# A change to a kernel

A Trainium2 kernel in raw Bass. Each change is traced through the code before it is run; then its result is given, and at the end why.

## The inputs

From the reference program:

~~~python
kernel_name = 'mk_adj_preln_d1_adj_r2_7d6f76'
_drawn_inputs = setup_inputs
def setup_inputs(seed: int=0):
    np.random.seed(seed)
    _w = jnp.asarray
    def _rec_inputs():
        import jax
        import jax.numpy as jnp
        _gk = jax.random.key(seed)
        x = -0.0005963 + 1.001 * jax.random.normal(jax.random.fold_in(_gk, 1), (64, 128, 384), jnp.float32)
        _a = jax.random.bernoulli(jax.random.fold_in(_gk, 2), 0.03125, (64, 128, 128))
        adj = _a
        return (x, adj)
    x, adj = _rec_inputs()
    def _L0_gnn_setup():
        import jax, jax.numpy as jnp
        import numpy as np
        ATT_HEAD = 12
        IN_DIM = 384
        OUT_DIM = IN_DIM // ATT_HEAD
        LEAKY_ALPHA = 0.2
        B, N = (8, 256)
        key = jax.random.key(seed)
        ks = jax.random.split(key, 8)
        feat_in = jax.random.normal(ks[0], (B, N, IN_DIM), dtype=jnp.float32)
        adj = jax.random.randint(ks[1], (B, N, N), 0, 2) > 0
        lim_W = float(np.sqrt(6.0 / (IN_DIM + OUT_DIM)))
        W = jax.random.uniform(ks[2], (ATT_HEAD, IN_DIM, OUT_DIM), minval=-lim_W, maxval=lim_W, dtype=jnp.float32)
        b = jnp.zeros((OUT_DIM,), dtype=jnp.float32)
        lim_w = float(np.sqrt(6.0 / (OUT_DIM + 1)))
        w_src = jax.random.uniform(ks[3], (ATT_HEAD, OUT_DIM, 1), minval=-lim_w, maxval=lim_w, dtype=jnp.float32)
        w_dst = jax.random.uniform(ks[4], (ATT_HEAD, OUT_DIM, 1), minval=-lim_w, maxval=lim_w, dtype=jnp.float32)
        std_H = float(np.sqrt(2.0 / (IN_DIM + IN_DIM)))
        H_w = jax.random.normal(ks[5], (IN_DIM, IN_DIM), dtype=jnp.float32) * std_H
        H_b = jax.random.normal(ks[6], (IN_DIM,), dtype=jnp.float32) * 0.01
        return {'feat_in': feat_in, 'adj': adj, 'W': W, 'b': b, 'w_src': w_src, 'w_dst': w_dst, 'H_w': H_w, 'H_b': H_b}
    _L0_gnn_all = _L0_gnn_setup()
    _L0_gnn_in = {k: v for k, v in _L0_gnn_all.items() if k in ('W', 'b', 'w_src', 'w_dst', 'H_w', 'H_b')}
    del _L0_gnn_all
    return {'x': x, 'adj': adj, 'L0_gnn_W': _L0_gnn_in['W'], 'L0_gnn_b': _L0_gnn_in['b'], 'L0_gnn_w_src': _L0_gnn_in['w_src'], 'L0_gnn_w_dst': _L0_gnn_in['w_dst'], 'L0_gnn_H_w': _L0_gnn_in['H_w'], 'L0_gnn_H_b': _L0_gnn_in['H_b']}
def setup_inputs(seed=0):
    import zlib
    import numpy as np
    out = dict(_drawn_inputs(seed))
    spreads = {'L0_gnn_b': (0.0, 0.1)}
    factors = {'L0_gnn_w_src': 3.24, 'L0_gnn_H_b': 34.149}
    for name, (base, spread) in spreads.items():
        noise = np.random.default_rng([zlib.crc32(name.encode()), seed]).standard_normal(out[name].shape)
        drawn = base * np.exp(spread * noise) if base else spread * noise
        out[name] = jnp.asarray(drawn.astype(out[name].dtype))
    for name, factor in factors.items():
        out[name] = (out[name] * factor).astype(out[name].dtype)
    return out
~~~

## The kernel

This version passes the check below. Parts that the changes do not touch are left out, as marked.

~~~python
from contextlib import ExitStack
import concourse.bass as bass
from concourse import mybir
F32 = mybir.dt.float32
BF16 = mybir.dt.bfloat16
F16 = mybir.dt.float16
ALU = mybir.AluOpType
ACT = mybir.ActivationFunctionType
AX = mybir.AxisListType
P = 128
NB = 64
D = 384
H = 12
E = D // H
KC = D // P
DG = 4
GB = 2
RING = 8
GR = RING // GB
LAG = 4
AHEAD = 3
FIRST = LAG + 1
EPS = 1e-5
LEAKY = 0.2
UG = 3
UNITS = H // UG
BF = 4
SLOTS = 9
NK = 4 * H
EXW = NK + 1
W_, Q_, R_, U_ = (slice(i * H, (i + 1) * H) for i in range(4))
WS = 64.0
CAP = 1e13
DEG = -200.0
def build(nc, x, adjT, W, b_heads, w_src, w_dst, HwT, H_b, out):
    with ExitStack() as ctx:
        def sb(name, shape, dt=F32):
            return ctx.enter_context(nc.sbuf_tensor(name, shape, dt))
        def bank(name):
            return ctx.enter_context(nc.psum_tensor(name, [P, 512], F32))
        def sem(name):
            return ctx.enter_context(nc.semaphore(name))
        W_sb = sb("W_sb", [P, 2, KC, D])
        W_hi = sb("W_hi", [P, 2, KC, D], F16)
        W_lo = sb("W_lo", [P, 2, KC, D], F16)
        ident = sb("ident", [P, P])
        ident_bf = sb("ident_bf", [P, P], BF16)
        ones_bf = sb("ones_bf", [P, P], BF16)
        deg_bf = sb("deg_bf", [P, 1], BF16)
        head_rows = sb("head_rows", [P, UG])
        minus_half = sb("minus_half", [P, 1])
        minus_one = sb("minus_one", [P, 1])
        dst_cols = sb("dst_cols", [P, KC * H])
        src_cols = sb("src_cols", [P, KC * H])
        proj = sb("proj", [P, KC, NK])
        BW = NK + D
        bias = sb("bias", [P, NK + BF])
        bias_rest = sb("bias_rest", [P, NK + BF])
        bias_part = sb("bias_part", [P, 3, NK + BF], BF16)
        bias_tab = sb("bias_tab", [P, BW], BF16)
        b1 = sb("b1", [P, D])
        dst_w = sb("dst_w", [P, KC])
        src_w = sb("src_w", [P, KC])
        warm = sb("warm", [P, 1])
        dst_row = sb("dst_row", [1, D])
        D_row = sb("D_row", [1, H])
# ... lines 67 to 77 left out
        hT_hi = sb("hT_hi", [P, 2, D], F16)
# ... lines 79 to 81 left out
        gate = sb("gate", [P, RING, D])
# ... lines 83 to 91 left out
        ind12 = sb("ind12", [P, GB * H], BF16)
        vtab = sb("vtab", [P, GB * P], BF16)
        rtab = sb("rtab", [P, GB * P], BF16)
        vT = sb("vT", [P, 2, UG, GB * P], BF16)
        rT = sb("rT", [P, 2, GB * P], BF16)
        ps_T = bank("ps_T")
        ps_hv = [bank("ps_hv0"), bank("ps_hv1")]
        ps_g = bank("ps_g")
        ps_m = bank("ps_m")
        ps_X = [bank("ps_X0"), bank("ps_X1")]
        ps_o = bank("ps_o")
        vT0 = vT[:, 0, 0:2, :].rearrange("p a i -> p (a i)")[:, 0:D]
        deg_ps = ps_m[:, P:P + GB * P]
        tab_ps = deg_ps.bitcast(BF16)
        pool_passed = sem("pool_passed")
# ... lines 107 to 113 left out
        rows_here = sem("rows_here")
        b_here = sem("b_here")
        proj_here = sem("proj_here")
        biases_here = sem("biases_here")
        zeroed = sem("zeroed")
        idents = sem("idents")
        const_step = sem("const_step")
        consts = sem("consts")
        bias_parts_step = sem("bias_parts_step")
        bias_parts = sem("bias_parts")
        b1_ready = sem("b1_ready")
        parts_ready = sem("parts_ready")
        rtab_ready = sem("rtab_ready")
        fb_ready = sem("fb_ready")
        bn_done = sem("bn_done")
        stats_done = sem("stats_done")
        pool_step = sem("pool_step")
        norm_ready = sem("norm_ready")
        h_ready = sem("h_ready")
        xh_ready = sem("xh_ready")
        hT_made = sem("hT_made")
        hi_ready = sem("hi_ready")
        lo_ready = sem("lo_ready")
# ... lines 137 to 140 left out
        gate_made = sem("gate_made")
        gate_ready = sem("gate_ready")
        thT_made = sem("thT_made")
        thT_ready = sem("thT_ready")
# ... lines 145 to 154 left out
        tab_ready = sem("tab_ready")
        tabT_made = sem("tabT_made")
        tabT_ready = sem("tabT_ready")
        X_made = sem("X_made")
# ... lines 159 to 166 left out
        def need(eng, s, value):
            if not isinstance(value, int):
                assert value.min_val > 0
            if not isinstance(value, int) or value > 0:
                eng.wait_ge(s, value)
        def settle(eng, passed):
            eng.sem_inc(passed, 1)
        def live(n):
            return not isinstance(n, int) or 0 <= n < NB
        def every_slot(eng, slot, ahead={}):
            turns = (NB - AHEAD - FIRST) // RING
            for k in range(-AHEAD, RING + FIRST):
                if k in ahead:
                    ahead[k]()
                slot(0, k)
            with eng.Fori(1, turns) as it:
                for k in range(FIRST, RING + FIRST):
                    slot(it, k)
            for k in range(FIRST, NB + LAG + 1 - turns * RING):
                slot(turns, k)
        def table(t):
            return t[:, :].rearrange("p (c s) -> p c s", s=32)[:, :, 0:UG * SLOTS]\
                .rearrange("p c (m s) -> p c m s", m=UG)
        def one(p, kd, count):
            return parts[:, p, kd, :].rearrange("p (c m o) -> p c m o", m=UG, o=1)\
                .broadcast_to((P, GB * UNITS, UG, count))
        def many(kd, count):
            return parts[:, 0:count, kd, :].rearrange("p s (c m) -> p c m s", m=UG)
# ... lines 195 to 197 left out
        NQ = NB // DG
        block = ctx.enter_context(nc.Block())
        @block.sync
        def _(sp):
            def load(q, par, n):
                need(sp, xh_ready, n - RING)
                if not isinstance(q, int):
                    settle(sp, sp_passed)
                need(sp, adj_cast, (q - 1) * (DG // GB))
                if not isinstance(q, int):
                    settle(sp, sp_passed)
                g = slice(par * DG, par * DG + DG)
                sp.dma_start(x_in[:, g, :], x_v[q]).then_inc(x_here[par], 16)
                sp.dma_start(adj_in[:, g, :], a_v[q]).then_inc(adj_here[par], 16)
            def store(q, par, n):
                sp.wait_ge(o_ready, n)
                settle(sp, sp_passed)
                g = slice(par * DG, par * DG + DG)
                sp.dma_start(o_v[q], o_sb[:, g, :]).then_inc(stored[par], 16)
            sp.dma_start(x_in[:, 0:1, :], x_v[0][:, 0:1, :]).then_inc(first_x_here, 16)
            sp.dma_start(W_sb[:, 0], W.rearrange("(c p) d -> p c d", p=P)).then_inc(W_here, 16)
            sp.dma_start(x_in[:, 1:DG, :], x_v[0][:, 1:DG, :]).then_inc(x_here[0], 16)
            sp.dma_start(W_sb[:, 1], HwT.rearrange("(c p) d -> p c d", p=P)).then_inc(H_here, 16)
            for w_here, w in ((dst_w, w_dst), (src_w, w_src)):
                sp.dma_start(w_here[:, :], w.rearrange("(c m) e o -> (m e) (c o)", c=KC),
                             allow_slow_non_contiguous=True).then_inc(proj_here, 16)
            sp.dma_start(adj_in[:, 0:DG, :], a_v[0]).then_inc(adj_here[0], 16)
            sp.dma_start(b1[:, :], b_heads.rearrange("(o d) -> o d", o=1).broadcast_to((P, D))).then_inc(b_here, 16)
            load(1, 1, 2 * DG)
            sp.wait_ge(bias_parts, 1)
            sp.dma_start(bias_tab[0:3, 0:NK], bias_part[0:1, :, 0:NK]).then_inc(biases_here, 16)
            for p in range(3):
                sp.dma_start(bias_tab[p:p + 1, NK:BW], bias_part[0:D // BF, p, NK:NK + BF])\
                    .then_inc(biases_here, 16)
            load(2, 0, 3 * DG)
            load(3, 1, 4 * DG)
            with sp.Fori(0, NQ // 2 - 2) as it:
                for par in range(2):
                    store(it * 2 + par, par, (it * 2 + par + 1) * DG)
                    load(it * 2 + par + 4, par, (it * 2 + par + 5) * DG)
            for q in range(NQ - 4, NQ):
                store(q, q % 2, (q + 1) * DG)
            for par in range(2):
                sp.wait_ge(stored[par], 16 * (NQ // 2))
        @block.gpsimd
        def _(pool):
            pool.memset(minus_half[:, :], -0.5).then_inc(const_step, 1)
            pool.memset(ident[:, :], 0.0).then_inc(const_step, 1)
            pool.wait_ge(const_step, 2)
            pool.affine_select(out=ident[:, :], in_=ident[:, :], compare_op=ALU.not_equal, fill=1.0, base=0,
                               pattern=[[-1, P]], channel_multiplier=1).then_inc(idents, 1)
            pool.wait_ge(idents, 1)
            pool.tensor_copy(ident_bf[:, :], ident[:, :]).then_inc(idents, 1)
            def add_one():
                pool.wait_ge(b_here, 16)
                pool.tensor_scalar(b1[:, :], b1[:, :], 1.0, None, ALU.add).then_inc(b1_ready, 1)
                pool.wait_ge(b1_ready, 1)
            def slot(it, k):
                n = it * RING + k
                n1, n2, n3 = n + 1, n + 2, n + 3
                r2, r3 = (k + 2) % RING, (k + 3) % RING
                if live(n - 1):
                    rl = (k - 1) % RING
                    pool.wait_ge(ex_ready, n)
                    need(pool, o_made, (n - RING) * UNITS)
                    settle(pool, pool_passed)
                    pool.tensor_scalar(uhv[:, rl, E:H * (E + 1):E + 1], ex[:, rl, U_], WS, 0.0, ALU.mult,
                                       ALU.add).then_inc(ucol_ready, 1)
                if k % GB == 0 and live(n - GB):
                    tables(it * GR + k // GB - 1, (k // GB - 1) % GR)
                if live(n3):
                    pool.wait_ge(stats_done, n3 + 1)
                    need(pool, h_ready, n3 + 1 - RING)
                    settle(pool, pool_passed)
                    pool.tensor_scalar(veps[:, r3, :], mv[:, r3, 1:2], EPS, None, ALU.add).then_inc(pool_step, 1)
                    pool.wait_ge(pool_step, n3 * 2 + 1)
                    pool.tensor_tensor(rstd[:, r3, :], veps[:, r3, :], minus_half[:, :], ALU.pow)\
                        .then_inc(pool_step, 1)
                    pool.wait_ge(pool_step, n3 * 2 + 2)
                    settle(pool, pool_passed)
                    pool.tensor_scalar(nbias[:, r3, :], mv[:, r3, 0:1], rstd[:, r3, :], -1.0, ALU.mult,
                                       ALU.mult).then_inc(norm_ready, 1)
                if k % GB == GB - 1 and live(n1):
                    q, par = it * GR + (k + 1) // GB, (k + 1) // GB % GR
                    g = slice(par * GB, par * GB + GB)
                    pool.wait_ge(adj_here[(k + 1) // DG % 2], (it + (k + 1) // RING + 1) * 16)
                    need(pool, adj_ready, q + 1 - GR)
                    need(pool, sd_made, (q + 1 - GR) * GB)
                    settle(pool, pool_passed)
                    pool.tensor_copy(adj_bf[:, g, :], adj_in[:, g, :]).then_inc(adj_cast, 1)
                if live(n - LAG):
                    m, pm = n - LAG, (k - LAG) % 2
                    pool.wait_ge(f_ready, m + 1)
                    pool.tensor_tensor(f1[:, pm, :], f1[:, pm, :], b1[:, :], ALU.add).then_inc(fb_ready, 1)
                if live(n2):
                    pool.wait_ge(h_ready, n2 + 1)
                    need(pool, o_ready, n2 + 1 - RING)
                    pool.tensor_tensor(xh[:, r2, :], x_in[:, r2, :], h[:, r2, :], ALU.add).then_inc(xh_ready, 1)
            def tables(q, par):
                g = slice(par * GB, par * GB + GB)
                exg = ex[:, g, 0:3 * H].rearrange("p b (k a) -> p k b a", k=3)
                def kinds(t):
                    return t.rearrange("p k (b a) -> p k b a", b=GB)
                steps = [q * 4]
                def step(ins):
                    ins.then_inc(tab_step, 1)
                    steps[0] = steps[0] + 1
                    pool.wait_ge(tab_step, steps[0])
                    settle(pool, pool_passed)
                pool.wait_ge(r_ready, q + 1)
                need(pool, tabT_made, q)
                need(pool, rtab_ready, q)
                settle(pool, pool_passed)
                for kd in range(3):
                    last = pool.tensor_copy(kinds(parts[:, 0])[:, kd], exg[:, kd])
                step(last)
                for kd in range(3):
                    last = pool.tensor_tensor(kinds(rest)[:, kd], exg[:, kd], kinds(parts[:, 0])[:, kd],
                                              ALU.subtract)
                step(last)
                step(pool.tensor_copy(parts[:, 1], rest[:, :, :]))
                pool.tensor_copy(ind12[:, :].rearrange("p (b a) -> p b a", b=GB),
                                 ex[:, g, NK:NK + 1].broadcast_to((P, GB, H)))
                step(pool.tensor_tensor(parts[:, 2], rest[:, :, :], parts[:, 1], ALU.subtract))
                pool.sem_inc(parts_ready, 1)
                V = table(vtab)
                W, Q = range(2)
                pool.tensor_copy(V[:, :, :, 0:3], one(0, W, 3))
                pool.tensor_copy(V[:, :, :, 3:5], one(1, W, 2))
                pool.tensor_copy(V[:, :, :, 5:6], one(2, W, 1))
                pool.tensor_copy(V[:, :, :, 6:9], many(Q, 3)).then_inc(tab_ready, 1)
            every_slot(pool, slot, {2: add_one})
        @block.scalar
        def _(act):
            def slot(it, k):
                n = it * RING + k
                n1, n2, m = n + 1, n + 2, n - LAG
                r0, r2 = k % RING, (k + 2) % RING
                if live(n):
                    act.wait_ge(hv_made, n + 1)
                    need(act, thT_made, n - 1)
                    act.activation(th[:, k % 2, :], ps_hv[k % 2][:, 0:D], ACT.Tanh, scale=1.0 / WS)\
                        .then_inc(th_ready, 1)
                if live(n1):
                    act.wait_ge(hT_made, n1 + 1)
                    need(act, gate_made, n1 - 1)
                    act.copy(hT_hi[:, (k + 1) % 2, :], ps_T[:, 0:D]).then_inc(hi_ready, 1)
                if k % GB == 1 and live(n - 1 - GB):
                    q, par = it * GR + k // GB - 1, (k // GB - 1) % 2
                    act.wait_ge(tabT_made, q + 1)
                    need(act, X_made, (q - 1) * GB * UNITS)
                    for a in range(UG):
                        act.mul(vT[:, par, a, :], tab_ps[:, 0:GB * P], head_rows[:, a:a + 1])
                    act.copy(rT[:, par, :], tab_ps[:, GB * P:2 * GB * P]).then_inc(tabT_ready, 1)
                if live(n2):
                    act.wait_ge(norm_ready, n2 + 1)
                    need(act, mix_step, (n2 - RING) * 3 + 2)
                    need(act, xh_ready, n2 + 1 - RING)
                    need(act, hT_made, n2 + 1 - RING)
                    act.activation(h[:, r2, :], x_in[:, r2, :], ACT.Relu, bias=nbias[:, r2, :],
                                   scale=rstd[:, r2, :]).then_inc(h_ready, 1)
                if k % GB == 0 and live(n - GB):
                    q = it * GR + k // GB - 1
                    R = table(rtab)
                    act.wait_ge(parts_ready, q + 1)
                    need(act, tabT_made, q)
                    act.copy(R[:, :, :, 0:3], many(2, 3))
                    act.copy(R[:, :, :, 3:5], many(2, 2))
                    act.copy(R[:, :, :, 5:6], one(0, 2, 1))
                    act.copy(R[:, :, :, 6:9], ind12[:, :].rearrange("p (c m o) -> p c m o", m=UG, o=1)
                             .broadcast_to((P, GB * UNITS, UG, 3))).then_inc(rtab_ready, 1)
                if live(n):
                    act.wait_ge(thT_made, n + 1)
                    need(act, sd_made, n - 1)
                    act.copy(thT[:, k % 2, :], ps_T[:, 0:D]).then_inc(thT_ready, 1)
                if live(n):
                    act.wait_ge(gate_made, n + 1)
                    need(act, mix_step, (n - RING) * 3 + 3)
                    act.activation(gate[:, r0, :], ps_g[:, 0:D], ACT.Tanh, scale=0.5 / WS).then_inc(gate_ready, 1)
                    act.wait_ge(sd_made, n + 1)
                    need(act, tab_ready, it * GR + k // GB - GR + 1)
                    need(act, ucol_ready, n + 1 - RING)
                    need(act, uhv_ready, n + 1 - RING)
                    act.activation(ex[:, r0, :], ps_m[:, 0:EXW], ACT.Exp).then_inc(ex_ready, 1)
                if live(m):
                    p = (k - LAG) % 2
                    act.wait_ge(fb_ready, m + 1)
                    act.activation(ef[:, p, :], f1[:, p, :], ACT.Exp, bias=minus_one[:, :]).then_inc(ef_ready, 1)
            act.wait_ge(zeroed, 1)
            act.dma_start(bias[0:D // BF, NK:NK + BF], H_b.rearrange("(p f) -> p f", f=BF)).then_inc(rows_here, 16)
            act.dma_start(dst_row[:, :], w_dst.rearrange("a e o -> o (a e)")).then_inc(rows_here, 16)
            act.wait_ge(const_step, 2)
            act.activation(warm[:, :], minus_half[:, :], ACT.Exp)
            def halve(w, here):
                act.wait_ge(here, 16)
                for c in range(KC):
                    act.mul(W_hi[:, w, c, :], W_sb[:, w, c, :], WS).then_inc(w_hi_ready, 1)
# ... lines 395 to 397 left out
            every_slot(act, slot, {-1: lambda: halve(0, W_here), 0: halve_H})
        @block.vector
        def _(dve):
            dve.memset(bias[:, :], 0.0).then_inc(zeroed, 1)
            dve.memset(dst_cols[:, :], 0.0)
            dve.memset(src_cols[:, :], 0.0).then_inc(zeroed, 1)
            dve.memset(bias_tab[:, :], 0.0)
            dve.memset(ones_bf[:, :], 1.0)
            dve.memset(minus_one[:, :], -1.0)
            dve.memset(vT0, 0.0)
            dve.memset(vtab[:, :], 0.0)
            dve.memset(rtab[:, :], 0.0)
            dve.memset(deg_bf[:, :], DEG).then_inc(consts, 1)
            def setup_biases():
                dve.wait_ge(rows_here, 32)
                dve.tensor_scalar(bias[:, NK:NK + BF], bias[:, NK:NK + BF], WS, None, ALU.mult)
                dve.tensor_reduce(D_row[:, :], dst_row[:, :].rearrange("p (a e) -> p a e", e=E), AX.X, ALU.add,
                                  apply_absolute_value=True).then_inc(bias_parts_step, 1)
                dve.wait_ge(bias_parts_step, 1)
                for cols, scale in ((W_, 1.0 - LEAKY), (Q_, 1.0), (R_, LEAKY - 1.0), (U_, -1.0)):
                    last = dve.tensor_scalar(bias[0:1, cols], D_row[:, :], scale, None, ALU.mult)
                last.then_inc(bias_parts_step, 1)
                dve.wait_ge(bias_parts_step, 2)
                dve.tensor_copy(bias_part[:, 0, :], bias[:, :]).then_inc(bias_parts_step, 1)
                dve.wait_ge(bias_parts_step, 3)
                dve.tensor_tensor(bias_rest[:, :], bias[:, :], bias_part[:, 0, :], ALU.subtract)\
                    .then_inc(bias_parts_step, 1)
                dve.wait_ge(bias_parts_step, 4)
                dve.tensor_copy(bias_part[:, 1, :], bias_rest[:, :]).then_inc(bias_parts_step, 1)
                dve.wait_ge(bias_parts_step, 5)
                dve.tensor_tensor(bias_part[:, 2, :], bias_rest[:, :], bias_part[:, 1, :], ALU.subtract)\
                    .then_inc(bias_parts, 1)
            def low_halves(w):
                for c in range(KC):
                    dve.wait_ge(w_hi_ready, KC * w + c + 1)
                    dve.scalar_tensor_tensor(out=W_lo[:, w, c, :], in0=W_sb[:, w, c, :], scalar=WS,
                                             in1=W_hi[:, w, c, :], op0=ALU.mult, op1=ALU.subtract)\
                        .then_inc(w_lo_ready, 1)
            def setup_rest():
                low_halves(1)
                dve.wait_ge(zeroed, 2)
                dve.wait_ge(proj_here, 32)
                for m in range(H // KC):
                    rows = slice(E * m, E * m + E)
                    for cols, w in ((dst_cols, dst_w), (src_cols, src_w)):
                        last = dve.tensor_copy(cols[rows, m:m + (KC - 1) * (H + H // KC) + 1:H + H // KC], w[rows, :])
                last.then_inc(zeroed, 1)
                dve.wait_ge(zeroed, 3)
                dv = dst_cols[:, :].rearrange("p (c a) -> p c a", a=H)
                sv = src_cols[:, :].rearrange("p (c a) -> p c a", a=H)
                for cols, w, scale in ((W_, dv, LEAKY - 1.0), (Q_, dv, -1.0), (R_, sv, LEAKY - 1.0), (U_, dv, 1.0)):
                    last = dve.tensor_scalar(proj[:, :, cols], w, scale, None, ALU.mult)
                last.then_inc(consts, 1)
                dve.wait_ge(idents, 2)
                iv = ident[:, :].rearrange("p (g s) -> p g s", s=32)
# ... lines 453 to 479 left out
            def mix(it, k, step):
# ... lines 481 to 485 left out
                elif step == 1:
                    dve.wait_ge(mix_step, c * 3 + 1)
                    dve.scalar_tensor_tensor(out=f1[:, pc, :], in0=h[:, rc, :], scalar=1.0, in1=f1[:, pc, :],
                                             op0=ALU.add, op1=ALU.subtract).then_inc(mix_step, 1)
                elif step == 2:
                    dve.wait_ge(mix_step, c * 3 + 2)
                    dve.scalar_tensor_tensor(out=f1[:, pc, :], in0=gate[:, rc, :], scalar=1.0, in1=f1[:, pc, :],
                                             op0=ALU.add, op1=ALU.mult).then_inc(mix_step, 1)
                else:
                    dve.wait_ge(mix_step, c * 3 + 3)
                    need(dve, stored[k // DG % 2], (it + k // RING) * 16)
                    dve.scalar_tensor_tensor(out=o_sb[:, rc, :], in0=f1[:, pc, :], scalar=-0.5,
                                             in1=xh[:, rc, :], op0=ALU.mult, op1=ALU.add).then_inc(o_ready, 1)
            def first_weights(it, k):
                if live(it * RING + k):
# ... lines 501 to 570 left out
                    divide(it, km)
                if live(n):
                    first_weights(it, km + 1)
            every_slot(dve, slot, {-2: setup_biases, -1: lambda: low_halves(0), 0: setup_rest})
        @block.tensor
        def _(pe):
            def outer(it, k, u):
                m = it * RING + k
                par, b4 = k // GB % 2, k % GB
                cols = slice(b4 * P, b4 * P + P)
                need(pe, E_ready, m * UNITS + u - 1)
                for a in range(UG):
                    last = pe.matmul(ps_X[u % 2][:, a * P:(a + 1) * P], vT[32 * u:32 * u + 32, par, a, cols],
                                     rT[32 * u:32 * u + 32, par, cols], start=True, stop=True)
                last.then_inc(X_made, 1)
            def keep_clock(some):
                pe.matmul(ps_g[:, 0:D], some[:, 0:P], some, start=True, stop=True)
            def attend(it, k, a):
                m = it * RING + k
                u, pos = a // UG, a % UG
                cols = slice(a * (E + 1), (a + 1) * (E + 1))
                if a == 0:
                    if not live(m + LAG):
                        pe.wait_ge(gate_ready, NB)
                        for _ in range(3):
                            keep_clock(W_hi[:, 0, 0, :])
                    pe.wait_ge(uhv_ready, m + 1)
                    pe.wait_ge(ucol_ready, m + 1)
                    need(pe, f_ready, m)
                if pos == 0:
                    pe.wait_ge(E_ready, m * UNITS + u + 1)
                last = pe.matmul(ps_o[:, cols], Ew[:, u, pos * P:(pos + 1) * P], uhv[:, k % RING, cols],
                                 start=True, stop=True)
                if pos == UG - 1:
                    last.then_inc(o_made, 1)
                if not live(m + LAG):
                    keep_clock(W_hi[:, 0, 0, :])
# ... lines 608 to 613 left out
            def slot(it, k):
# ... lines 615 to 620 left out
                if live(n):
                    pe.wait_ge(hi_ready, n + 1)
                    need(pe, uhv_ready, n - 1)
                    for c in range(KC):
                        pe.matmul(hv, hi[c], W_hi[:, 0, c, :], start=(c == 0), stop=False)
                        pe.matmul(hv, hi[c], W_lo[:, 0, c, :], start=False, stop=False)
                    pe.wait_ge(lo_ready, n + 1)
                q = it * GR + k // GB - 1
                if k % GB == 1 and live(n - 1 - GB):
                    pe.wait_ge(tab_ready, q + 1)
                    pe.wait_ge(rtab_ready, q + 1)
                    need(pe, adj_ready, q + 1)
                    if live(n - 1):
                        pe.wait_ge(ex_ready, n)
# ... lines 635 to 649 left out
                for c in range(KC):
                    if live(n):
                        last = pe.matmul(hv, lo[c], W_hi[:, 0, c, :], start=False, stop=(c == KC - 1))
                        if c == KC - 1:
                            last.then_inc(hv_made, 1)
                    if live(m):
                        attend(it, km, c)
                if live(n1):
                    pe.wait_ge(h_ready, n1 + 1)
                    need(pe, thT_ready, n)
                    for c in range(KC):
                        last = pe.transpose(ps_T[:, c * P:(c + 1) * P], h[:, r1, c * P:(c + 1) * P], ident[:, :])
                    last.then_inc(hT_made, 1)
                if isinstance(n, int) and n == 0:
                    pe.wait_ge(w_lo_ready, 2 * KC)
                    pe.wait_ge(consts, 3)
                if live(n):
                    need(pe, gate_ready, n)
                for c in range(KC):
                    if live(n):
                        pe.matmul(g, hi[c], W_hi[:, 1, c, :], start=(c == 0), stop=False)
# ... lines 671 to 691 left out
                if live(n):
# ... lines 693 to 699 left out
                        need(pe, tabT_ready, it * GR + k // GB)
                    tc = [thT[:, p0, c * P:(c + 1) * P] for c in range(KC)]
                    pe.matmul(ps_m[:, 0:NK], tc[0], proj[:, 0, :], start=True, stop=False)
                    pe.matmul(g, lo[2], W_hi[:, 1, 2, :], start=False, stop=False)
                    pe.matmul(ps_m[:, 0:NK], tc[1], proj[:, 1, :], start=False, stop=False)
                    if isinstance(n, int) and n == 0:
                        pe.wait_ge(biases_here, 64)
                    pe.matmul(g, ones_bf[:, :], bias_tab[:, NK:BW], start=False, stop=True).then_inc(gate_made, 1)
                    pe.matmul(ps_m[:, 0:NK], tc[2], proj[:, 2, :], start=False, stop=False)
                    pe.matmul(ps_m[:, 0:NK], ones_bf[:, :], bias_tab[:, 0:NK], start=False, stop=True)
                    if k % GB == 0:
                        pe.wait_ge(adj_cast, it * GR + k // GB + 1)
                    pe.matmul(ps_m[:, NK:EXW], adj_bf[:, r0, :], deg_bf[:, :], start=True, stop=True)\
                        .then_inc(sd_made, 1)
            def warm_up(count):
                pe.wait_ge(consts, 1)
                for _ in range(count):
                    keep_clock(vT0)
            def weights():
                warm_up(8)
                pe.wait_ge(w_lo_ready, KC)
            pe.wait_ge(idents, 2)
            every_slot(pe, slot, {-1: lambda: warm_up(10), 0: weights})
def kernel(x, adj, L0_gnn_W, L0_gnn_b, L0_gnn_w_src, L0_gnn_w_dst, L0_gnn_H_w, L0_gnn_H_b):
# ... lines 724 to 726 left out
    arrays = {
# ... lines 728 to 730 left out
        "b_heads": np.tile(L0_gnn_b, H),
# ... lines 732 to 737 left out
    args = [nc.dram_tensor(name, a.shape, mybir.dt.from_np(a.dtype), kind="ExternalInput").ap()
            for name, a in arrays.items()]
    args.append(nc.dram_tensor("out", arrays["x"].shape, F32, kind="ExternalOutput").ap())
# ... lines 741 to 744 left out
~~~

## The check

Each version is built for the chip and then run in the instruction-level simulator with its race detector on. The run must end, and the outputs must be finite and agree with the reference within bounds. A version can fail by a data race, a semaphore race, a deadlock, NaN or inf, wrong values, a read of memory that it has not written, or a refusal by the build. The simulator fills memory that was never written with NaN and refuses most reads of bytes that still belong to an earlier tile. The race detector takes semaphore waits and drains, with what follows from them, as order. Queue order serves between TensorE's matmuls and transposes, except in the row-tile case below; on another engine it does not order a compute instruction's write after an earlier compute instruction's read, whatever the distance. It also counts as data races, when nothing orders them, two engines on one PSUM bank and 32-partition quadrant, reads included; two matmuls from different row tiles of one tiling mode into one bank and quadrant; and two Pool instructions in which different Q7 cores both read or both write the same 16 partitions, the cores being counted from each operand's start partition. A wait on an engine's compute instruction covers its earlier compute instructions. Most reads of SBUF or PSUM bytes last written under another tensor's name are refused, padding included.

## Change 1, to the kernel above

~~~diff
--- before.py
+++ after.py
@@ -24,7 +24,6 @@
 LEAKY = 0.2
 UG = 3
 UNITS = H // UG
-BF = 4
 SLOTS = 9
 NK = 4 * H
 EXW = NK + 1
@@ -53,11 +52,11 @@
         dst_cols = sb("dst_cols", [P, KC * H])
         src_cols = sb("src_cols", [P, KC * H])
         proj = sb("proj", [P, KC, NK])
-        BW = NK + D
-        bias = sb("bias", [P, NK + BF])
-        bias_rest = sb("bias_rest", [P, NK + BF])
-        bias_part = sb("bias_part", [P, 3, NK + BF], BF16)
-        bias_tab = sb("bias_tab", [P, BW], BF16)
+        shifts = sb("shifts", [1, NK])
+        shifts_rest = sb("shifts_rest", [1, NK])
+        shifts_part = sb("shifts_part", [1, 3, NK], BF16)
+        shifts_tab = sb("shifts_tab", [P, NK], BF16)
+        Hb = sb("Hb", [P, D])
         b1 = sb("b1", [P, D])
         dst_w = sb("dst_w", [P, KC])
         src_w = sb("src_w", [P, KC])
@@ -92,15 +91,15 @@
         ind12 = sb("ind12", [P, GB * H], BF16)
         vtab = sb("vtab", [P, GB * P], BF16)
         rtab = sb("rtab", [P, GB * P], BF16)
-        vT = sb("vT", [P, 2, UG, GB * P], BF16)
-        rT = sb("rT", [P, 2, GB * P], BF16)
+        vT = sb("vT", [P, 2, GB * P], BF16)
+        rT = sb("rT", [P, 2, UG, GB * P], BF16)
         ps_T = bank("ps_T")
         ps_hv = [bank("ps_hv0"), bank("ps_hv1")]
         ps_g = bank("ps_g")
         ps_m = bank("ps_m")
         ps_X = [bank("ps_X0"), bank("ps_X1")]
         ps_o = bank("ps_o")
-        vT0 = vT[:, 0, 0:2, :].rearrange("p a i -> p (a i)")[:, 0:D]
+        blank = rT[:, 0, 0:2, :].rearrange("p a i -> p (a i)")[:, 0:D]
         deg_ps = ps_m[:, P:P + GB * P]
         tab_ps = deg_ps.bitcast(BF16)
         pool_passed = sem("pool_passed")
@@ -114,16 +113,17 @@
         rows_here = sem("rows_here")
         b_here = sem("b_here")
         proj_here = sem("proj_here")
-        biases_here = sem("biases_here")
+        shifts_here = sem("shifts_here")
         zeroed = sem("zeroed")
         idents = sem("idents")
         const_step = sem("const_step")
         consts = sem("consts")
-        bias_parts_step = sem("bias_parts_step")
-        bias_parts = sem("bias_parts")
-        b1_ready = sem("b1_ready")
+        shifts_step = sem("shifts_step")
+        shifts_split = sem("shifts_split")
+        rows_step = sem("rows_step")
         parts_ready = sem("parts_ready")
-        rtab_ready = sem("rtab_ready")
+        q_ready = sem("q_ready")
+        qb_ready = sem("qb_ready")
         fb_ready = sem("fb_ready")
         bn_done = sem("bn_done")
         stats_done = sem("stats_done")
@@ -222,13 +222,11 @@
                 sp.dma_start(w_here[:, :], w.rearrange("(c m) e o -> (m e) (c o)", c=KC),
                              allow_slow_non_contiguous=True).then_inc(proj_here, 16)
             sp.dma_start(adj_in[:, 0:DG, :], a_v[0]).then_inc(adj_here[0], 16)
-            sp.dma_start(b1[:, :], b_heads.rearrange("(o d) -> o d", o=1).broadcast_to((P, D))).then_inc(b_here, 16)
+            for row, v in ((Hb, H_b), (b1, b_heads)):
+                sp.dma_start(row[:, :], v.rearrange("(o d) -> o d", o=1).broadcast_to((P, D))).then_inc(b_here, 16)
+            sp.wait_ge(shifts_split, 1)
+            sp.dma_start(shifts_tab[0:3, :], shifts_part[:, :, :]).then_inc(shifts_here, 16)
             load(1, 1, 2 * DG)
-            sp.wait_ge(bias_parts, 1)
-            sp.dma_start(bias_tab[0:3, 0:NK], bias_part[0:1, :, 0:NK]).then_inc(biases_here, 16)
-            for p in range(3):
-                sp.dma_start(bias_tab[p:p + 1, NK:BW], bias_part[0:D // BF, p, NK:NK + BF])\
-                    .then_inc(biases_here, 16)
             load(2, 0, 3 * DG)
             load(3, 1, 4 * DG)
             with sp.Fori(0, NQ // 2 - 2) as it:
@@ -248,10 +246,11 @@
                                pattern=[[-1, P]], channel_multiplier=1).then_inc(idents, 1)
             pool.wait_ge(idents, 1)
             pool.tensor_copy(ident_bf[:, :], ident[:, :]).then_inc(idents, 1)
-            def add_one():
-                pool.wait_ge(b_here, 16)
-                pool.tensor_scalar(b1[:, :], b1[:, :], 1.0, None, ALU.add).then_inc(b1_ready, 1)
-                pool.wait_ge(b1_ready, 1)
+            def setup_rows():
+                pool.wait_ge(b_here, 32)
+                pool.tensor_scalar(Hb[:, :], Hb[:, :], WS, None, ALU.mult).then_inc(rows_step, 1)
+                pool.tensor_scalar(b1[:, :], b1[:, :], 1.0, None, ALU.add).then_inc(rows_step, 1)
+                pool.wait_ge(rows_step, 2)
             def slot(it, k):
                 n = it * RING + k
                 n1, n2, n3 = n + 1, n + 2, n + 3
@@ -264,7 +263,11 @@
                     pool.tensor_scalar(uhv[:, rl, E:H * (E + 1):E + 1], ex[:, rl, U_], WS, 0.0, ALU.mult,
                                        ALU.add).then_inc(ucol_ready, 1)
                 if k % GB == 0 and live(n - GB):
-                    tables(it * GR + k // GB - 1, (k // GB - 1) % GR)
+                    table_parts(it * GR + k // GB - 1, (k // GB - 1) % GR)
+                if live(n - 1):
+                    rl = (k - 1) % RING
+                    pool.wait_ge(q_ready, n)
+                    pool.tensor_tensor(gate[:, rl, :], gate[:, rl, :], Hb[:, :], ALU.add).then_inc(qb_ready, 1)
                 if live(n3):
                     pool.wait_ge(stats_done, n3 + 1)
                     need(pool, h_ready, n3 + 1 - RING)
@@ -293,7 +296,7 @@
                     pool.wait_ge(h_ready, n2 + 1)
                     need(pool, o_ready, n2 + 1 - RING)
                     pool.tensor_tensor(xh[:, r2, :], x_in[:, r2, :], h[:, r2, :], ALU.add).then_inc(xh_ready, 1)
-            def tables(q, par):
+            def table_parts(q, par):
                 g = slice(par * GB, par * GB + GB)
                 exg = ex[:, g, 0:3 * H].rearrange("p b (k a) -> p k b a", k=3)
                 def kinds(t):
@@ -305,8 +308,7 @@
                     pool.wait_ge(tab_step, steps[0])
                     settle(pool, pool_passed)
                 pool.wait_ge(r_ready, q + 1)
-                need(pool, tabT_made, q)
-                need(pool, rtab_ready, q)
+                need(pool, tab_ready, q)
                 settle(pool, pool_passed)
                 for kd in range(3):
                     last = pool.tensor_copy(kinds(parts[:, 0])[:, kd], exg[:, kd])
@@ -320,35 +322,30 @@
                                  ex[:, g, NK:NK + 1].broadcast_to((P, GB, H)))
                 step(pool.tensor_tensor(parts[:, 2], rest[:, :, :], parts[:, 1], ALU.subtract))
                 pool.sem_inc(parts_ready, 1)
-                V = table(vtab)
-                W, Q = range(2)
-                pool.tensor_copy(V[:, :, :, 0:3], one(0, W, 3))
-                pool.tensor_copy(V[:, :, :, 3:5], one(1, W, 2))
-                pool.tensor_copy(V[:, :, :, 5:6], one(2, W, 1))
-                pool.tensor_copy(V[:, :, :, 6:9], many(Q, 3)).then_inc(tab_ready, 1)
-            every_slot(pool, slot, {2: add_one})
+            every_slot(pool, slot, {1: setup_rows})
         @block.scalar
         def _(act):
             def slot(it, k):
                 n = it * RING + k
                 n1, n2, m = n + 1, n + 2, n - LAG
                 r0, r2 = k % RING, (k + 2) % RING
+                if live(n1):
+                    act.wait_ge(hT_made, n1 + 1)
+                    need(act, gate_made, n1 - 1)
+                    act.copy(hT_hi[:, (k + 1) % 2, :], ps_T[:, 0:D]).then_inc(hi_ready, 1)
                 if live(n):
                     act.wait_ge(hv_made, n + 1)
                     need(act, thT_made, n - 1)
                     act.activation(th[:, k % 2, :], ps_hv[k % 2][:, 0:D], ACT.Tanh, scale=1.0 / WS)\
                         .then_inc(th_ready, 1)
-                if live(n1):
-                    act.wait_ge(hT_made, n1 + 1)
-                    need(act, gate_made, n1 - 1)
-                    act.copy(hT_hi[:, (k + 1) % 2, :], ps_T[:, 0:D]).then_inc(hi_ready, 1)
                 if k % GB == 1 and live(n - 1 - GB):
                     q, par = it * GR + k // GB - 1, (k // GB - 1) % 2
                     act.wait_ge(tabT_made, q + 1)
                     need(act, X_made, (q - 1) * GB * UNITS)
+                    act.copy(vT[:, par, :], tab_ps[:, 0:GB * P])
                     for a in range(UG):
-                        act.mul(vT[:, par, a, :], tab_ps[:, 0:GB * P], head_rows[:, a:a + 1])
-                    act.copy(rT[:, par, :], tab_ps[:, GB * P:2 * GB * P]).then_inc(tabT_ready, 1)
+                        last = act.mul(rT[:, par, a, :], tab_ps[:, GB * P:2 * GB * P], head_rows[:, a:a + 1])
+                    last.then_inc(tabT_ready, 1)
                 if live(n2):
                     act.wait_ge(norm_ready, n2 + 1)
                     need(act, mix_step, (n2 - RING) * 3 + 2)
@@ -356,16 +353,25 @@
                     need(act, hT_made, n2 + 1 - RING)
                     act.activation(h[:, r2, :], x_in[:, r2, :], ACT.Relu, bias=nbias[:, r2, :],
                                    scale=rstd[:, r2, :]).then_inc(h_ready, 1)
+                if live(n - 1):
+                    rl = (k - 1) % RING
+                    act.wait_ge(qb_ready, n)
+                    act.activation(gate[:, rl, :], gate[:, rl, :], ACT.Tanh, scale=0.5 / WS).then_inc(gate_ready, 1)
                 if k % GB == 0 and live(n - GB):
                     q = it * GR + k // GB - 1
-                    R = table(rtab)
+                    V, R = table(vtab), table(rtab)
+                    w_, q_, r_ = range(3)
                     act.wait_ge(parts_ready, q + 1)
                     need(act, tabT_made, q)
-                    act.copy(R[:, :, :, 0:3], many(2, 3))
-                    act.copy(R[:, :, :, 3:5], many(2, 2))
-                    act.copy(R[:, :, :, 5:6], one(0, 2, 1))
+                    act.copy(V[:, :, :, 0:3], one(0, w_, 3))
+                    act.copy(V[:, :, :, 3:5], one(1, w_, 2))
+                    act.copy(V[:, :, :, 5:6], one(2, w_, 1))
+                    act.copy(V[:, :, :, 6:9], many(q_, 3))
+                    act.copy(R[:, :, :, 0:3], many(r_, 3))
+                    act.copy(R[:, :, :, 3:5], many(r_, 2))
+                    act.copy(R[:, :, :, 5:6], one(0, r_, 1))
                     act.copy(R[:, :, :, 6:9], ind12[:, :].rearrange("p (c m o) -> p c m o", m=UG, o=1)
-                             .broadcast_to((P, GB * UNITS, UG, 3))).then_inc(rtab_ready, 1)
+                             .broadcast_to((P, GB * UNITS, UG, 3))).then_inc(tab_ready, 1)
                 if live(n):
                     act.wait_ge(thT_made, n + 1)
                     need(act, sd_made, n - 1)
@@ -373,9 +379,9 @@
                 if live(n):
                     act.wait_ge(gate_made, n + 1)
                     need(act, mix_step, (n - RING) * 3 + 3)
-                    act.activation(gate[:, r0, :], ps_g[:, 0:D], ACT.Tanh, scale=0.5 / WS).then_inc(gate_ready, 1)
+                    act.copy(gate[:, r0, :], ps_g[:, 0:D]).then_inc(q_ready, 1)
                     act.wait_ge(sd_made, n + 1)
-                    need(act, tab_ready, it * GR + k // GB - GR + 1)
+                    need(act, parts_ready, it * GR + k // GB - GR + 1)
                     need(act, ucol_ready, n + 1 - RING)
                     need(act, uhv_ready, n + 1 - RING)
                     act.activation(ex[:, r0, :], ps_m[:, 0:EXW], ACT.Exp).then_inc(ex_ready, 1)
@@ -383,8 +389,6 @@
                     p = (k - LAG) % 2
                     act.wait_ge(fb_ready, m + 1)
                     act.activation(ef[:, p, :], f1[:, p, :], ACT.Exp, bias=minus_one[:, :]).then_inc(ef_ready, 1)
-            act.wait_ge(zeroed, 1)
-            act.dma_start(bias[0:D // BF, NK:NK + BF], H_b.rearrange("(p f) -> p f", f=BF)).then_inc(rows_here, 16)
             act.dma_start(dst_row[:, :], w_dst.rearrange("a e o -> o (a e)")).then_inc(rows_here, 16)
             act.wait_ge(const_step, 2)
             act.activation(warm[:, :], minus_half[:, :], ACT.Exp)
@@ -398,35 +402,33 @@
             every_slot(act, slot, {-1: lambda: halve(0, W_here), 0: halve_H})
         @block.vector
         def _(dve):
-            dve.memset(bias[:, :], 0.0).then_inc(zeroed, 1)
             dve.memset(dst_cols[:, :], 0.0)
             dve.memset(src_cols[:, :], 0.0).then_inc(zeroed, 1)
-            dve.memset(bias_tab[:, :], 0.0)
+            dve.memset(shifts_tab[:, :], 0.0)
             dve.memset(ones_bf[:, :], 1.0)
             dve.memset(minus_one[:, :], -1.0)
-            dve.memset(vT0, 0.0)
+            dve.memset(blank, 0.0)
             dve.memset(vtab[:, :], 0.0)
             dve.memset(rtab[:, :], 0.0)
             dve.memset(deg_bf[:, :], DEG).then_inc(consts, 1)
-            def setup_biases():
-                dve.wait_ge(rows_here, 32)
-                dve.tensor_scalar(bias[:, NK:NK + BF], bias[:, NK:NK + BF], WS, None, ALU.mult)
+            def setup_shifts():
+                dve.wait_ge(rows_here, 16)
                 dve.tensor_reduce(D_row[:, :], dst_row[:, :].rearrange("p (a e) -> p a e", e=E), AX.X, ALU.add,
-                                  apply_absolute_value=True).then_inc(bias_parts_step, 1)
-                dve.wait_ge(bias_parts_step, 1)
+                                  apply_absolute_value=True).then_inc(shifts_step, 1)
+                dve.wait_ge(shifts_step, 1)
                 for cols, scale in ((W_, 1.0 - LEAKY), (Q_, 1.0), (R_, LEAKY - 1.0), (U_, -1.0)):
-                    last = dve.tensor_scalar(bias[0:1, cols], D_row[:, :], scale, None, ALU.mult)
-                last.then_inc(bias_parts_step, 1)
-                dve.wait_ge(bias_parts_step, 2)
-                dve.tensor_copy(bias_part[:, 0, :], bias[:, :]).then_inc(bias_parts_step, 1)
-                dve.wait_ge(bias_parts_step, 3)
-                dve.tensor_tensor(bias_rest[:, :], bias[:, :], bias_part[:, 0, :], ALU.subtract)\
-                    .then_inc(bias_parts_step, 1)
-                dve.wait_ge(bias_parts_step, 4)
-                dve.tensor_copy(bias_part[:, 1, :], bias_rest[:, :]).then_inc(bias_parts_step, 1)
-                dve.wait_ge(bias_parts_step, 5)
-                dve.tensor_tensor(bias_part[:, 2, :], bias_rest[:, :], bias_part[:, 1, :], ALU.subtract)\
-                    .then_inc(bias_parts, 1)
+                    last = dve.tensor_scalar(shifts[:, cols], D_row[:, :], scale, None, ALU.mult)
+                last.then_inc(shifts_step, 1)
+                dve.wait_ge(shifts_step, 2)
+                dve.tensor_copy(shifts_part[:, 0, :], shifts[:, :]).then_inc(shifts_step, 1)
+                dve.wait_ge(shifts_step, 3)
+                dve.tensor_tensor(shifts_rest[:, :], shifts[:, :], shifts_part[:, 0, :], ALU.subtract)\
+                    .then_inc(shifts_step, 1)
+                dve.wait_ge(shifts_step, 4)
+                dve.tensor_copy(shifts_part[:, 1, :], shifts_rest[:, :]).then_inc(shifts_step, 1)
+                dve.wait_ge(shifts_step, 5)
+                dve.tensor_tensor(shifts_part[:, 2, :], shifts_rest[:, :], shifts_part[:, 1, :], ALU.subtract)\
+                    .then_inc(shifts_split, 1)
             def low_halves(w):
                 for c in range(KC):
                     dve.wait_ge(w_hi_ready, KC * w + c + 1)
@@ -435,14 +437,14 @@
                         .then_inc(w_lo_ready, 1)
             def setup_rest():
                 low_halves(1)
-                dve.wait_ge(zeroed, 2)
+                dve.wait_ge(zeroed, 1)
                 dve.wait_ge(proj_here, 32)
                 for m in range(H // KC):
                     rows = slice(E * m, E * m + E)
                     for cols, w in ((dst_cols, dst_w), (src_cols, src_w)):
                         last = dve.tensor_copy(cols[rows, m:m + (KC - 1) * (H + H // KC) + 1:H + H // KC], w[rows, :])
                 last.then_inc(zeroed, 1)
-                dve.wait_ge(zeroed, 3)
+                dve.wait_ge(zeroed, 2)
                 dv = dst_cols[:, :].rearrange("p (c a) -> p c a", a=H)
                 sv = src_cols[:, :].rearrange("p (c a) -> p c a", a=H)
                 for cols, w, scale in ((W_, dv, LEAKY - 1.0), (Q_, dv, -1.0), (R_, sv, LEAKY - 1.0), (U_, dv, 1.0)):
@@ -489,6 +491,7 @@
                                              op0=ALU.add, op1=ALU.subtract).then_inc(mix_step, 1)
                 elif step == 2:
                     dve.wait_ge(mix_step, c * 3 + 2)
+                    dve.wait_ge(gate_ready, c + 1)
                     dve.scalar_tensor_tensor(out=f1[:, pc, :], in0=gate[:, rc, :], scalar=1.0, in1=f1[:, pc, :],
                                              op0=ALU.add, op1=ALU.mult).then_inc(mix_step, 1)
                 else:
@@ -571,7 +574,7 @@
                     divide(it, km)
                 if live(n):
                     first_weights(it, km + 1)
-            every_slot(dve, slot, {-2: setup_biases, -1: lambda: low_halves(0), 0: setup_rest})
+            every_slot(dve, slot, {-2: setup_shifts, -1: lambda: low_halves(0), 0: setup_rest})
         @block.tensor
         def _(pe):
             def outer(it, k, u):
@@ -579,10 +582,9 @@
                 par, b4 = k // GB % 2, k % GB
                 cols = slice(b4 * P, b4 * P + P)
                 need(pe, E_ready, m * UNITS + u - 1)
-                for a in range(UG):
-                    last = pe.matmul(ps_X[u % 2][:, a * P:(a + 1) * P], vT[32 * u:32 * u + 32, par, a, cols],
-                                     rT[32 * u:32 * u + 32, par, cols], start=True, stop=True)
-                last.then_inc(X_made, 1)
+                pe.matmul(ps_X[u % 2][:, 0:UG * P].rearrange("p (a i) -> p a i", a=UG),
+                          vT[32 * u:32 * u + 32, par, cols], rT[32 * u:32 * u + 32, par, :, cols],
+                          start=True, stop=True).then_inc(X_made, 1)
             def keep_clock(some):
                 pe.matmul(ps_g[:, 0:D], some[:, 0:P], some, start=True, stop=True)
             def attend(it, k, a):
@@ -591,7 +593,7 @@
                 cols = slice(a * (E + 1), (a + 1) * (E + 1))
                 if a == 0:
                     if not live(m + LAG):
-                        pe.wait_ge(gate_ready, NB)
+                        pe.wait_ge(q_ready, NB)
                         for _ in range(3):
                             keep_clock(W_hi[:, 0, 0, :])
                     pe.wait_ge(uhv_ready, m + 1)
@@ -624,11 +626,17 @@
                     for c in range(KC):
                         pe.matmul(hv, hi[c], W_hi[:, 0, c, :], start=(c == 0), stop=False)
                         pe.matmul(hv, hi[c], W_lo[:, 0, c, :], start=False, stop=False)
+                if live(n1):
+                    pe.wait_ge(h_ready, n1 + 1)
+                    need(pe, thT_ready, n)
+                    for c in range(KC):
+                        last = pe.transpose(ps_T[:, c * P:(c + 1) * P], h[:, r1, c * P:(c + 1) * P], ident[:, :])
+                    last.then_inc(hT_made, 1)
+                if live(n):
                     pe.wait_ge(lo_ready, n + 1)
                 q = it * GR + k // GB - 1
                 if k % GB == 1 and live(n - 1 - GB):
                     pe.wait_ge(tab_ready, q + 1)
-                    pe.wait_ge(rtab_ready, q + 1)
                     need(pe, adj_ready, q + 1)
                     if live(n - 1):
                         pe.wait_ge(ex_ready, n)
@@ -654,17 +662,11 @@
                             last.then_inc(hv_made, 1)
                     if live(m):
                         attend(it, km, c)
-                if live(n1):
-                    pe.wait_ge(h_ready, n1 + 1)
-                    need(pe, thT_ready, n)
-                    for c in range(KC):
-                        last = pe.transpose(ps_T[:, c * P:(c + 1) * P], h[:, r1, c * P:(c + 1) * P], ident[:, :])
-                    last.then_inc(hT_made, 1)
                 if isinstance(n, int) and n == 0:
                     pe.wait_ge(w_lo_ready, 2 * KC)
                     pe.wait_ge(consts, 3)
                 if live(n):
-                    need(pe, gate_ready, n)
+                    need(pe, q_ready, n)
                 for c in range(KC):
                     if live(n):
                         pe.matmul(g, hi[c], W_hi[:, 1, c, :], start=(c == 0), stop=False)
@@ -700,13 +702,12 @@
                         need(pe, tabT_ready, it * GR + k // GB)
                     tc = [thT[:, p0, c * P:(c + 1) * P] for c in range(KC)]
                     pe.matmul(ps_m[:, 0:NK], tc[0], proj[:, 0, :], start=True, stop=False)
-                    pe.matmul(g, lo[2], W_hi[:, 1, 2, :], start=False, stop=False)
+                    pe.matmul(g, lo[2], W_hi[:, 1, 2, :], start=False, stop=True).then_inc(gate_made, 1)
                     pe.matmul(ps_m[:, 0:NK], tc[1], proj[:, 1, :], start=False, stop=False)
+                    pe.matmul(ps_m[:, 0:NK], tc[2], proj[:, 2, :], start=False, stop=False)
                     if isinstance(n, int) and n == 0:
-                        pe.wait_ge(biases_here, 64)
-                    pe.matmul(g, ones_bf[:, :], bias_tab[:, NK:BW], start=False, stop=True).then_inc(gate_made, 1)
-                    pe.matmul(ps_m[:, 0:NK], tc[2], proj[:, 2, :], start=False, stop=False)
-                    pe.matmul(ps_m[:, 0:NK], ones_bf[:, :], bias_tab[:, 0:NK], start=False, stop=True)
+                        pe.wait_ge(shifts_here, 16)
+                    pe.matmul(ps_m[:, 0:NK], ones_bf[:, :], shifts_tab[:, :], start=False, stop=True)
                     if k % GB == 0:
                         pe.wait_ge(adj_cast, it * GR + k // GB + 1)
                     pe.matmul(ps_m[:, NK:EXW], adj_bf[:, r0, :], deg_bf[:, :], start=True, stop=True)\
@@ -714,7 +715,7 @@
             def warm_up(count):
                 pe.wait_ge(consts, 1)
                 for _ in range(count):
-                    keep_clock(vT0)
+                    keep_clock(blank)
             def weights():
                 warm_up(8)
                 pe.wait_ge(w_lo_ready, KC)
~~~

### Trace

1. Hunks in order.
 - `BF` goes. `bias*` become `shifts*`, all but `shifts_tab` on partition 0. `Hb` [P, D] fp32 is added.
 - `vT` loses the head axis and `rT` gains it. `blank` aliases `rT`.
 - Semaphores: `q_ready`, `qb_ready`, `rows_step` and `shifts_*` come in. `rtab_ready`, `b1_ready` and `bias*` go.
 - SP: two broadcast loads on `b_here`; one `shifts_tab` load, now before `load(1, ...)`.
 - Pool: `setup_rows` at k=1, a `gate` + `Hb` add, and table building removed.
 - ACT: the hT copy precedes Tanh; gate is a raw copy and then a later Tanh; both tables are built here.
 - DVE: `zeroed` renumbered, `setup_shifts`, a `gate_ready` wait in mix.
 - PE: one 3-D outer matmul; h transposes moved before the `lo_ready` wait; bias matmul removed; `gate_made` on the last `lo` matmul.

2. Shifts. `dst_row` comes by one DMA, and DVE waits `rows_here` 16. The steps 1 to 5 each have an increment, then `shifts_split`. SP waits for it, so the earlier `shifts_tab` memset is also complete. The destination [3, 48] matches the source [1, 3, 48]. PE waits `shifts_here` 16. Rows 3 to 127 are zero and three bf16 parts are summed, so the values match the old ones.

3. SP now waits `shifts_split` before `load(1, 1, 8)`. Does setup need group 1? `setup_shifts` runs at DVE k=-2, after slot -3, which handles at most image 0 from the first load. The `dst_row` DMA heads the ACT queue. No cycle shows.

4. `b_here`: two DMAs share it, but the wait is the full total 32, so no partial count can pass it. The Hb and b1 scalings give `rows_step` 2, which Pool itself waits for. The first use of Hb is in slot (0,1) for image 0; of b1, at k=4. `zeroed` is now 1 after the memsets and 2 after the copies; the waits match.

5. Gate ring, image n. ACT waits `gate_made` n+1 and the mix of n-8, copies, and increments `q_ready`. Pool at slot n+1 waits `q_ready` n+1, adds, and increments `qb_ready`. ACT at slot n+1 waits `qb_ready`, applies Tanh, and increments `gate_ready`. DVE step 2 waits `gate_ready, c + 1`. For n=8 slot 0 is rewritten after mix step 3 of image 0 was reached. For n=63 the `live(n - 1)` parts run at n=64. PE's next write of `ps_g` waits `q_ready`, and Tanh no longer reads that bank. The bias is WS·H_b, undone by 0.5/WS. This closes.

6. Could ACT and Pool wait on each other here? On an even k Pool first does `table_parts`, which needs `r_ready` for images n-2 and n-1, whose `ex` ACT wrote in earlier slots, and `tab_ready` q, from two slots before. Then comes `qb_ready`. ACT previously waited `parts_ready` almost at the same place. No printed line makes a cycle; DVE's slot order is left out.

7. Tables. ACT reads `parts` and `ind12` after `parts_ready` q+1 and signals `tab_ready`. Pool waits `tab_ready` q before rewriting them. ACT writes vtab and rtab only after `tabT_made` q. The `ex` reuse wait moves to `parts_ready`; Pool's last reads of `ex` precede the final `step`, which was waited for. PE's single `tab_ready` wait covers both tables since both come from ACT, in front of that increment.

8. Outer product. Stationary [32, 128], moving [32, 3, 128], output [128, 3, 128]: 384 fp32 columns, one bank. The head mask moves to the other factor of the same contraction, so each product is unchanged. `ps_X[u % 2]` keeps its `E_ready` wait. `blank` is 384 contiguous bf16, memset before `consts` 1; ACT overwrites it only after `tabT_made` 1, behind the warm-up matmuls.

9. ACT order. The hT copy now waits `hT_made, n1 + 1` before `hv_made, n + 1`. PE makes hT first in the slot, needing `h_ready` n1+1 and `thT_ready` n, both from ACT slot n-1. There is no cycle. `hT_hi` reuse waits `gate_made` n1-1, and that increment is on the final gate matmul.

10. `ps_T`. The contents are h(n+1) transposed, then th(n) transposed. ACT reads h for `hT_hi`. The low half needs the transposed fp32 h, which lies only in `ps_T`, and `lo_ready` announces it; the DVE lines that produce it are left out. Before the change PE ran `pe.wait_ge(lo_ready, n + 1)` and later in the slot transposed h(n+1) into `ps_T`. Now the transposes stand before that wait. Does something else order them?

11. Middle trip, n=20. In slot 19 PE transposed h(20), then th(19) into the same bank. The latter must have waited for the low-half read of h(20), in the left-out lines, or the passing kernel would race. Slot 20's transposes follow on the TensorE queue, so this trip closes under that reading.

12. First trip. Slot -1 transposes h(0), and no th(-1) exists, so a wait placed with the th transposes does not occur. In slot 0 PE waits `w_lo_ready` 3 and `hi_ready` 1, issues hv matmuls, waits `h_ready` 2, then transposes h(1) into `ps_T`. `need(pe, thT_ready, 0)` and `need(pe, uhv_ready, -1)` emit nothing. `hi_ready` 1 covers only ACT's read. `w_lo_ready` 3 comes from `low_halves(0)`, run before DVE slot -1.

13. Does `h_ready` 2 imply the low half of image 0? ACT makes h(1) in slot -1 after `norm_ready` 2, which comes from Pool slot -2 and `stats_done` 2. With AHEAD at 3 those statistics belong to DVE slot -2, before a low half that needs h(0) transposed. Its reuse needs are non-positive. So no printed line orders DVE's read of `ps_T` before PE's overwrite. A left-out PE wait on `lo_ready` 1 in slot -1 would; the old wait in slot 0 would then have been redundant.

14. Space: the net growth is small and the total cannot be formed from the printed lines.

15. Weighing. Gate, tables, shifts and outer product close. The open place is slot 0, where PE writes `ps_T` before `pe.wait_ge(lo_ready, n + 1)`, against DVE's read on the same bank and quadrants. The forecast is a data race there, conditional on the left-out PE lines having no wait in slot -1; otherwise a pass is likely.

Verdict before the run: it fails with a data race (chance of passing: 42 in 100).

### Result

The version failed with a data race.

~~~text
PsumBankConflict: PSUM bank conflict (core 0): PE WRITE(ps_T) and the earlier DVE READ(ps_T) both use PSUM bank 0, partitions 0-31, and nothing orders them: the earlier instruction is DVE instruction #27 and engine PE is only synchronized with DVE instructions through #25.
Prior Instruction I-2056 : DVE TensorTensor wait:S[hi_ready]>=1 out=[dt.float16@hT_lo_set:[[768, 128], [1, 384]]] in=[dt.float32@ps_T_set:[[512, 128], [1, 384]], dt.float16@hT_hi_set:[[768, 128], [1, 384]]] op=AluOpType.subtract  update:S[lo_ready]++1
Current Instruction I-3393 :  PE Matmult wait:S[h_ready]>=2 out=[dt.float32@ps_T_set:[[512, 128], [1, 128]]] in=[dt.float32@ident_set:[[128, 128], [1, 128]], dt.float32@h_set+384:[[3072, 128], [1, 128]]] start_tensor_calc=True stop_tensor_calc=True is_transpose=True tile_size=(128, 128) tile_position=(0, 0) 
~~~

## Trying a fix

Step 12 found it: Matmult I-3393, waiting `h_ready` 2, transposes h(1) into `ps_T` while nothing orders it behind the read of h(0) there by DVE #27 (I-2056); PE knows DVE only through #25. `lo_ready` 1, which I-2056 raises, must be awaited before those transposes.

~~~diff
--- before.py
+++ after.py
@@ -627,4 +627,5 @@
                         pe.matmul(hv, hi[c], W_hi[:, 0, c, :], start=(c == 0), stop=False)
                         pe.matmul(hv, hi[c], W_lo[:, 0, c, :], start=False, stop=False)
+                    pe.wait_ge(lo_ready, n + 1)
                 if live(n1):
                     pe.wait_ge(h_ready, n1 + 1)
@@ -633,6 +634,4 @@
                         last = pe.transpose(ps_T[:, c * P:(c + 1) * P], h[:, r1, c * P:(c + 1) * P], ident[:, :])
                     last.then_inc(hT_made, 1)
-                if live(n):
-                    pe.wait_ge(lo_ready, n + 1)
                 q = it * GR + k // GB - 1
                 if k % GB == 1 and live(n - 1 - GB):
~~~

The wait returns to its place behind the `W_lo` products, now in front of the early transposes, so I-2056 is finished first. The low half of image n needs `hi_ready` n+1 from ACT slot n-1, not h(n+1) transposed, so no cycle appears. No semaphore count or space changes. A fault later in the gate ring or the tables may have been hidden, since the run stopped in slot 0; a pass is likely. Chance of passing: 84 in 100.

The patched version passed the check.

The pass confirms that `lo_ready` n+1 ahead of the transposes ends the conflict and that no further fault shows under this check; the patched version was not run on a chip. It is a cure. The early transposes stay ahead of `attend`, but in each of slots 0 to 62 they now stand behind the low half. A wait for n = 0 alone might do, if left-out lines order later slots; the forecast's "no cycle appears" also rested partly on left-out DVE lines.

## Why change 1 failed

The deciding rule is the check's bank-and-quadrant rule: two engines on one PSUM bank and quadrant need an order, reads included. Before the change, `pe.wait_ge(lo_ready, n + 1)` stood ahead of the h transposes in slot 0. The Trainium skill's page "PSUM — Partial Sum Buffer" says such an overlap raises `PSUM_COLLISION` and that colliding reads mostly return wrong data. A chip would be exposed too: h(1) may also replace h(0) before the low half is taken.

The trace in hindsight. The forecast of the trace was right, by the real cause. Steps 12 and 13 decided it, and the message settles the doubt about a left-out wait in slot -1: there was none that covered this read. Step 9 is false in one detail, "PE makes hT first in the slot": PE first waits `hi_ready` n+1 and, where positive, `uhv_ready` n-1, and issues six `hv` matmuls, as step 12 has it. Step 6 has the same slip, "Pool first does `table_parts`": the `uhv` column, with its wait on `ex_ready` n, stands ahead of it. Step 4 speaks of the "Hb and b1 scalings", but `b1` has 1.0 added. Nothing in the verdict rested on these details. Step 11 rested on left-out lines for the wait before the th transposes. The two passing versions support its inference that some order stands there, since th(19) overwrites h(20) before slot 20's `lo_ready` wait is reached; they do not show which line makes it. Step 13 guessed the DVE slot of the statistics, and step 3 which image slot -3 handles. The patched version keeps the rest of the change, so the closures on gate, tables, shifts and outer product stand under this check.

To carry over. When an engine's access to a shared PSUM bank moves ahead of a semaphore wait, list every access by another engine that the wait covered, reads included, and redo the first trip, where waits at value 0 vanish and an intervening write may not exist.
